# A change to a kernel

A Trainium2 kernel in raw Bass. Each change is traced through the code before it is run; then its result is given, and at the end why.

## The inputs

From the reference program:

~~~python
kernel_name = 'mk_cond_seq_d2_seqx_r4_5d80af'
~~~

The reference program's inputs, by name, type and shape:

~~~text
x: float32 [4, 512, 288]
cond_1152: float32 [4, 288]
L0_cond_w_mod: float32 [288, 1728]
L0_cond_b_mod: float32 [1728]
L0_cond_w_qkv: float32 [288, 864]
L0_cond_b_qkv: float32 [864]
L0_cond_g_q: float32 [18]
L0_cond_g_k: float32 [18]
L0_cond_w_proj: float32 [288, 288]
L0_cond_b_proj: float32 [288]
L0_cond_w1: float32 [288, 1152]
L0_cond_b1: float32 [1152]
L0_cond_w2: float32 [1152, 288]
L0_cond_b2: float32 [288]
L1_cond_w_adaln: float32 [288, 1728]
L1_cond_b_adaln: float32 [1728]
L1_cond_w_qkv: float32 [288, 864]
L1_cond_b_qkv: float32 [864]
L1_cond_w_proj: float32 [288, 288]
L1_cond_b_proj: float32 [288]
L1_cond_w_gate: float32 [288, 4]
L1_cond_w1: float32 [4, 288, 1152]
L1_cond_b1: float32 [4, 1152]
L1_cond_w2: float32 [4, 1152, 288]
L1_cond_b2: float32 [4, 288]
~~~

## The kernel

This version passes the check below. Parts that the changes do not touch are left out, as marked.

~~~python
from contextlib import ExitStack
import concourse.bass as bass
from concourse import mybir
F32 = mybir.dt.float32
F32R = mybir.dt.float32r
ALU = mybir.AluOpType
ACT = mybir.ActivationFunctionType
AX = mybir.AxisListType.X
P = 128
B = 4
NB = 512
TB = NB // P
T = B * TB
C = 288
CR = C - 2 * P
NH = 16
HD = C // NH
HG = 4
NG = NH // HG
GC = HG * HD
# ... lines 21 to 26 left out
M_ROW = 3 * HD
def f(ap):
    return ap.bitcast(F32)
PAIRS = [(0, 0), (1, 1), (0, 2), (1, 3), (2, 0), (3, 1), (4, 4)]
# ... lines 31 to 39 stand in the diff
        rounds = B - 2
        self.uses, self.start, n = {}, {}, 0
        for section, uses, times in (
                ("before", self.PREPARED, 1),
                ("first", [u for u in self.BODY if u not in self.OUTPUT], 1),
                ("loop", self.BODY, rounds),
                ("last", [u for u in self.BODY if u not in self.PREPARED], 1),
                ("after", self.OUTPUT, 1)):
            self.uses[section], self.start[section] = uses, n
            n += len(uses) * times
    def at(self, use, where):
        section, b = where
        n = self.start[section] + self.uses[section].index(use)
        turn = n // 2 + 1
        if section == "loop":
            turn = b * (len(self.BODY) // 2) + (turn - len(self.BODY) // 2)
        return n % 2, turn
ORDER = BankOrder()
# ... lines 58 to 64 left out
def setup(nc, sem, sb, pb, L, S, first):
# ... lines 66 to 68 left out
    with ctx:
# ... lines 70 to 168 left out
        def _(dve):
# ... lines 170 to 175 left out
            dve.tensor_copy(pick[:, :, :], S["ident"][0:B, 0:B].unsqueeze(2).to_broadcast([B, B, P])
# ... lines 177 to 193 left out
        def _(pe):
# ... lines 195 to 213 left out
            for v, part in enumerate((0, 1, 3, 4)):
                for k, rows in ((0, P), (1, P), (2, CR)):
                    at = 16 + (3 * v + k) * 4
                    pe.transpose(ps_small[0:rows, 0, at:at + 4],
# ... lines 218 to 228 left out
def attention(nc, sem, sb, pb, L, S):
    l = L["l"]
    head_norm = l == 0
    X, ident = S["X"], S["ident"]
    Wqkv, Wproj, modT, gates = S["Wqkv"], S["Wproj"], S["modT"], S["gates"]
    SCALE = float(HD) ** -0.5
    ctx = ExitStack()
    with ctx:
        def t(name, shape, dt=F32):
            return sb(ctx, f"{name}_a{l}", shape, dt)
# ... lines 239 to 248 left out
        XS = t("XS", [P, 5, NB], F32R)
        qk = t("qk", [P, 2, QKW])
# ... lines 251 to 257 stand in the diff
        QKN = t("QKN", [P, TB, 2 * NG, HD, HG])
        v_in = t("v_in", [P, TB, C])
        V = t("V", [P, TB, NH, HD + 1])
        src = t("src", [GC, 4, NB], F32R)
        zero_row = t("zero_row", [NH, P], F32R)
        STK = [t(f"STK{g}", [KS_ROWS, 2, HG, NB], F32R) for g in range(NG)]
        neg_max = t("neg_max", [P, HG * TB])
# ... lines 265 to 271 stand in the diff
        ps_ring = pb(ctx, f"ps_ring{l}", [P, 3, 512], F32)
        ps_out = pb(ctx, f"ps_out{l}", [P, 512], F32)
# ... lines 274 to 286 left out
        full = [s("full0"), s("full1")]
        free = [s("free0"), s("free1")]
# ... lines 289 to 291 left out
        cen_done = s("cen_done")
# ... lines 293 to 299 left out
        v_done = s("v_done")
# ... lines 301 to 308 left out
        ot_done = s("ot_done")
        rden_done = s("rden_done")
        o_hi = s("o_hi")
        y_gated = s("y_gated")
        x_done = s("x_done")
# ... lines 314 to 318 left out
        SCORES = HG * TB
# ... lines 320 to 324 left out
        def _(pe):
            def fill(use, where):
                k, n = ORDER.at(use, where)
                if not isinstance(n, int) or n > 1:
                    pe.wait_ge(free[k], n - 1)
                return ps_shared[:, k, :], full[k]
            def transposes(use, where, rows, tile):
                ps, filled = fill(use, where)
                for i in range(TB):
                    mm = pe.transpose(ps[0:rows, P * i:P * i + P], tile(i), ident[:, :])
                mm.then_inc(filled, 1)
            def x_transposes(where, nb, uses):
                pe.wait_ge(xn_done, nb * TB + TB)
                for c, (use, rows) in enumerate((("xA", P), ("xB", P), ("xC", CR))):
                    if use in uses:
                        transposes(use, where, rows, lambda i: xn[:, i, P * c:P * c + rows])
            def o_transposes(where):
                for c, (use, rows) in enumerate((("oA", P), ("oB", P), ("oC", CR))):
                    transposes(use, where, rows, lambda i: ON[:, i, P * c:P * c + rows])
            def qk_transposes(where, g):
                for s_, name in enumerate("qk"):
                    transposes(f"{name}{g}", where, GC,
                               lambda i: QKN[:, i, NG * s_ + g, :, :].rearrange("p d j -> p (d j)"))
            def out_transposes(where, b, g):
                pe.wait_ge(ot_done, b * NG + (g + 1))
                transposes(f"o{g}", where, P, lambda i: OT[:, P * i:P * i + P])
            def qkv(where, nb, i):
                if i == 0:
                    pe.wait_ge(xs_hi, nb * 4 + 4)
                    pe.wait_ge(xs_lo, nb * 2 + 2)
                    pe.wait_ge(xs_lo_rest, nb + 1)
                for h in range(2):
                    ps, filled = fill(f"qkv{i}{'ab'[h]}", where)
                    for n, (w, x) in enumerate(PAIRS):
                        r = rows_of(w)
                        mm = pe.matmul(ps[:, 0:HALF], XS[0:r, x, P * i:P * i + P],
# ... lines 361 to 371 stand in the diff
                        mm = pe.matmul(ps[:, 0:C], XS[0:r, x, P * i:P * i + P], Wproj[0:r, w, :],
                                       start=(n == 0), stop=(n == len(PAIRS) - 1))
                    mm.then_inc(filled, 1)
            def max_scores(g, j, i):
                pe.matmul(ps_max[:, (i * HG + j) % 2, :], STK[g][:, 0, j, P * i:P * i + P],
                          STK[g][:, 1, j, :], start=True, stop=True).then_inc(max_full, 1)
            def exp_scores(b, g, n):
                i, j = divmod(n, HG)
                if n >= 3:
                    pe.wait_ge(ring_done, events(b, g) + (n - 2))
                elif n == 1:
                    pe.wait_ge(ring_done, events(b, g))
                elif n == 0 and not (isinstance(b, int) and b == 0 and g == 0):
# ... lines 385 to 387 left out
            def max_rows(n_groups, before):
                pe.wait_ge(max_done, n_groups * SCORES)
                if before is not None:
                    pe.wait_ge(ring_done, before)
                pe.transpose(ps_ring[0:SCORES, SCORES % 3, 0:P], neg_max[:, :], ident[:, :]
                             ).then_inc(ring_full, 1)
            def values(b, g, i):
                for j in range(HG):
                    pe.wait_ge(ring_done, events(b, g) + (HG * i + j + 1))
                    mm = pe.matmul(ps_out[32 * j:32 * j + HD + 1, :], V[:, i, HG * g + j, :],
                                   probs[:, i % 2, j, :], start=(i == 0), stop=(i == TB - 1))
                mm.then_inc(pv_done, 1)
            def batch(section, b):
                where, nb = (section, b), b + 1
                prepares, projects = section != "last", section != "first"
                for g in range(NG):
                    ahead = (g + 1) % NG
                    has_ahead = g < NG - 1 or prepares
                    pe.wait_ge(m_loaded, b * (16 * NG) + (16 * g + 16))
                    for i in range(TB):
                        for j in range(HG):
                            n = HG * i + j
                            exp_scores(b, g, n)
                            if has_ahead:
                                if n == 0:
                                    pe.wait_ge(loaded[ahead],
                                               (nb if ahead == 0 else b) * LOADS + FIRST_LOADS)
# ... lines 415 to 449 stand in the diff
                qkv(before, 0, i)
            pe.wait_ge(qkn_done, TB)
            for g in range(NG - 1):
                qk_transposes(before, g)
            pe.wait_ge(inited, 2)
            pe.wait_ge(loaded[0], FIRST_LOADS)
            for i in range(TB):
                for j in range(HG):
                    if i * HG + j >= 2:
                        pe.wait_ge(max_done, i * HG + j - 1)
                    max_scores(0, j, i)
            max_rows(1, None)
            batch("first", 0)
            with pe.Fori(1, B - 1) as b:
                batch("loop", b)
            batch("last", B - 1)
# ... lines 466 to 472 stand in the diff
                if isinstance(nb, int) and nb <= 1:
                    act.wait_ge(coef_done, nb + 1)
                if isinstance(nb, int) and nb == 1:
                    k, n = ORDER.at("xC", ("before", None))
                    act.wait_ge(full[k], n)
                elif not isinstance(nb, int):
                    act.wait_ge(x_done, nb - 2)
                    act.sem_inc(parted, 1)
                for i in range(TB):
                    one = bass.ds(nb * TB + i, 1)
                    act.activation(xn[:, i:i + 1, :], X[:, one, :], ACT.Identity,
# ... lines 484 to 492 stand in the diff
                    act.activation(XS[:, c, :], xt[:, c, :], ACT.Copy).then_inc(xs_hi, 1)
                k, n = ORDER.at("xC", where)
                act.wait_ge(free[k], n)
                act.activation(XS[0:CR, 4, :], xt_rest[:, :], ACT.Copy).then_inc(xs_hi, 1)
                act.activation(XS[2 * CR:3 * CR, 4, :], xt_rest[:, :], ACT.Copy).then_inc(xs_hi, 1)
            def squares(nb, i):
                if head_norm:
                    if not (isinstance(nb, int) and nb == 0 and i == 0):
                        act.wait_ge(h_var_done, nb * TB + i)
                    act.wait_ge(cen_done, nb * TB + (i + 1))
                    act.activation(qk_sq[:, :], qk_cen[:, i % 2, :], ACT.Square).then_inc(sq_done, 1)
            def qk_hi(where, nb, g):
                first = isinstance(nb, int) and nb == 0
                if g >= 1:
                    act.wait_ge(loaded[g - 1], nb * LOADS + FIRST_LOADS)
                elif not first:
                    act.wait_ge(loaded[NG - 1], (nb - 1) * LOADS + FIRST_LOADS)
                for name in "qk":
                    k, n = ORDER.at(f"{name}{g}", where)
                    act.wait_ge(full[k], n)
# ... lines 513 to 520 left out
            def o_hi_parts(where):
                for c, (use, rows) in enumerate((("oA", P), ("oB", P), ("oC", CR))):
                    k, n = ORDER.at(use, where)
                    act.wait_ge(full[k], n)
                    if c < 2:
                        act.activation(XS[:, c, :], ps_shared[:, k, :], ACT.Copy).then_inc(o_hi, 1)
                    else:
                        for at in (0, 2 * CR):
                            act.activation(XS[at:at + CR, 4, :], ps_shared[0:CR, k, :], ACT.Copy
                                           ).then_inc(o_hi, 1)
            def batch(section, b):
                where, nb = (section, b), b + 1
                prepares, projects = section != "last", section != "first"
                if prepares:
                    normalise(nb)
                for g in range(NG):
                    for i in range(TB):
                        if i >= 2:
                            act.wait_ge(pv_done, b * (NG * TB) + (TB * g + i - 1))
                        for j in range(HG):
                            n = HG * i + j
# ... lines 542 to 563 stand in the diff
            normalise(0)
            x_hi(before)
            for i in range(TB):
                squares(0, i)
            for g in range(NG - 1):
                qk_hi(before, 0, g)
            max_rows(0, 0)
            batch("first", 0)
            with act.Fori(1, B - 1) as b:
                batch("loop", b)
            batch("last", B - 1)
            o_hi_parts(("after", None))
        @block.vector
        def _(dve):
            def coefficients(n, tiles):
                for i in tiles:
# ... lines 580 to 582 left out
                for i in tiles:
                    mv = dve.bn_aggr(mean_var[:, i, :], stats[:, i, :])
                mv.then_inc(mv_done, 1)
            def modulate(where, nb, uses):
                for c, use in enumerate(("xA", "xB", "xC")):
                    if use in uses:
                        k, n = ORDER.at(use, where)
                        dst = xt_rest[:, :] if c == 2 else xt[:, c, :]
                        rows = CR if c == 2 else P
                        dve.wait_ge(full[k], n)
                        dve.sem_inc(parted, 1)
                        dve.tensor_scalar(dst, ps_shared[0:rows, k, :],
                                          modT[0:rows, 1, c, bass.ds(nb, 1)],
                                          modT[0:rows, 0, c, bass.ds(nb, 1)],
                                          ALU.mult, ALU.add).then_inc(free[k], 1)
            def x_lo_rest(nb):
                dve.wait_ge(xs_hi, nb * 4 + 4)
                dve.tensor_tensor(XS[CR:2 * CR, 4, :], xt_rest[:, :], f(XS[0:CR, 4, :]),
                                  ALU.subtract).then_inc(xs_lo_rest, 1)
            def qkv(where, nb, i):
# ... lines 603 to 608 stand in the diff
                                      ALU.add).then_inc(free[ka], 1)
                else:
                    dve.tensor_tensor(
                        QKN[:, i, 0:cut, :, :].rearrange("p g d j -> p g j d"),
                        ps_shared[:, ka, 0:HALF].rearrange("p (g j d) -> p g j d", g=cut, j=HG),
                        bias[:, 0:HALF].rearrange("p (g j d) -> p g j d", g=cut, j=HG),
                        ALU.add).then_inc(free[ka], 1)
                dve.wait_ge(full[kb], nb_)
                rest = QKW - HALF
                if head_norm:
                    dve.tensor_tensor(qk[:, i % 2, HALF:QKW], ps_shared[:, kb, 0:rest],
                                      bias[:, HALF:QKW], ALU.add).then_inc(qk_done, 1)
                else:
                    dve.tensor_tensor(
                        QKN[:, i, cut:2 * NG, :, :].rearrange("p g d j -> p g j d"),
                        ps_shared[:, kb, 0:rest].rearrange("p (g j d) -> p g j d", g=2 * NG - cut, j=HG),
                        bias[:, HALF:QKW].rearrange("p (g j d) -> p g j d", g=2 * NG - cut, j=HG),
                        ALU.add).then_inc(qkn_done, 1)
                if where[0] != "before":
                    dve.wait_ge(v_done, nb)
                dve.tensor_tensor(v_in[:, i, :], ps_shared[:, kb, rest:HALF], bias[:, QKW:3 * C],
                                  ALU.add).then_inc(free[kb], 1)
                if head_norm:
                    n = nb * TB + (i + 1)
                    dve.wait_ge(qk_done, n)
# ... lines 634 to 642 stand in the diff
                if not isinstance(n, int) or n > 1:
                    dve.wait_ge(h_v_done, n - 1)
                dve.wait_ge(sq_done, n)
                dve.reduce_sum(h_var[:, :], qk_sq[:, :].rearrange("p (h d) -> p h d", d=HD),
                               AX).then_inc(h_var_done, 1)
            def head_gain(nb, i):
                dve.wait_ge(cen_scaled, nb * TB + (i + 1))
                for s_ in range(2):
                    gn = dve.tensor_tensor(
                        QKN[:, i, NG * s_:NG * s_ + NG, :, :].rearrange("p g d j -> p g j d"),
                        qk_cen[:, i % 2, C * s_:C * s_ + C].rearrange("p (g j d) -> p g j d", g=NG, j=HG),
                        S["gain"][:, s_, :].unsqueeze(1).unsqueeze(1).to_broadcast([P, NG, HG, HD]),
                        ALU.mult)
                gn.then_inc(qkn_done, 1)
            def qk_lo(where, nb, g):
                for s_, name in enumerate("qk"):
                    k, _ = ORDER.at(f"{name}{g}", where)
                    dve.wait_ge(hi_done, nb * (2 * NG) + (2 * g + s_ + 1))
                    dve.tensor_tensor(src[:, LO_OF[name], :], ps_shared[0:GC, k, :],
                                      f(src[:, HI_OF[name], :]), ALU.subtract).then_inc(free[k], 1)
            def maxima(n, done):
                dve.wait_ge(max_full, done + (n + 1))
                dve.reduce_max(neg_max[:, (n % HG) * TB + n // HG:(n % HG) * TB + n // HG + 1],
                               ps_max[:, n % 2, :], AX, negate=True).then_inc(max_done, 1)
# ... lines 667 to 681 stand in the diff
                    k, _ = ORDER.at(use, where)
                    dve.wait_ge(o_hi, ob * 4 + (c + 1))
                    dve.tensor_tensor(XS[:, 2 + c, :], ps_shared[:, k, :], f(XS[:, c, :]),
                                      ALU.subtract).then_inc(free[k], 1)
                k, _ = ORDER.at("oC", where)
# ... lines 687 to 694 stand in the diff
                                      ALU.add).then_inc(free[k], 1)
            def batch(section, b):
                where, nb = (section, b), b + 1
                prepares, projects = section != "last", section != "first"
                for g in range(NG):
                    for i in range(TB):
# ... lines 701 to 740 stand in the diff
            dve.memset(f(zero_row[:, :]), 0.0)
            dve.memset(f(STK[0][:, 0, :, :]), 0.0)
            dve.memset(f(STK[0][:, 1, :, :]), 1.0).then_inc(inited, 1)
            modulate(before, 0, ("xA", "xB", "xC"))
            x_lo_rest(0)
# ... lines 746 to 750 left out
            for i in range(TB):
                qkv(before, 0, i)
                if head_norm and i >= 1:
                    head_squares(0, i - 1)
                    head_gain(0, i - 1)
            if head_norm:
                head_squares(0, TB - 1)
                head_gain(0, TB - 1)
            for g in range(NG - 1):
                qk_lo(before, 0, g)
            for n in range(SCORES):
                maxima(n, 0)
            batch("first", 0)
            with dve.Fori(1, B - 1) as b:
                batch("loop", b)
# ... lines 766 to 772 stand in the diff
                pool.wait_ge(mv_done, n + 1)
                pool.tensor_scalar(var_eps[:, tiles, :], mean_var[:, tiles, 1:2], EPS, 1.0,
                                   ALU.add, ALU.mult)
                pool.tensor_scalar(neg_mean[:, tiles, :], mean_var[:, tiles, 0:1], -1.0, 1.0,
                                   ALU.mult, ALU.mult).then_inc(ve_done, 1)
                pool.wait_ge(ve_done, n + 1)
                pool.tensor_tensor(rstd[:, tiles, :], var_eps[:, tiles, :],
                                   S["neg_half"][:, tiles].unsqueeze(2), ALU.pow).then_inc(rstd_done, 1)
                pool.wait_ge(rstd_done, n + 1)
                pool.tensor_tensor(neg_mean_rstd[:, tiles, :], neg_mean[:, tiles, :], rstd[:, tiles, :],
                                   ALU.mult).then_inc(coef_done, 1)
# ... lines 784 to 788 left out
            def centre(where, nb, i):
                n = nb * TB + i
                pool.wait_ge(h_mean_done, n + 1)
                if where[0] != "before" or i >= 2:
                    pool.wait_ge(qkn_done, n - 1)
# ... lines 794 to 800 stand in the diff
                pool.wait_ge(h_var_done, n)
                pool.sem_inc(parted, 1)
                pool.tensor_scalar(h_v[:, :], h_var[:, :], 1.0 / HD, EPS, ALU.mult, ALU.add
# ... lines 804 to 808 left out
                pool.tensor_tensor(
                    qk_cen[:, i % 2, :].rearrange("p (h d) -> p h d", d=HD),
                    qk_cen[:, i % 2, :].rearrange("p (h d) -> p h d", d=HD),
                    h_rstd[:, :].unsqueeze(2).to_broadcast([P, 2 * NH, HD]),
                    ALU.mult).then_inc(cen_scaled, 1)
            def copy_v(where, nb):
                k, n = ORDER.at("qkv3b", where)
                pool.wait_ge(free[k], n)
                if where[0] != "before":
                    pool.wait_ge(pv_done, nb * (NG * TB))
                    pool.sem_inc(parted, 1)
                pool.tensor_scalar(V[:, :, :, 0:HD].rearrange("p i h d -> p (i h) d"),
                                   v_in[:, :, :].rearrange("p i (h d) -> p (i h) d", d=HD),
                                   1.0, 1.0, ALU.mult, ALU.mult).then_inc(v_done, 1)
            def add_output(where, ob):
                for i in range(TB):
                    k, n = ORDER.at(f"proj{i}", where)
                    pool.wait_ge(free[k], n)
                pool.sem_inc(parted, 1)
                gate = gates[:, 0, bass.ds(ob, 1), :]
                pool.tensor_tensor(y[:, :, :], y[:, :, :], gate.to_broadcast([P, TB, C]), ALU.mult
                                   ).then_inc(y_gated, 1)
                pool.wait_ge(y_gated, ob + 1)
                pool.sem_inc(parted, 1)
                x_batch = X[:, bass.ds(ob * TB, TB), :]
                pool.tensor_tensor(x_batch, x_batch, y[:, :, :], ALU.add).then_inc(x_done, 1)
            def batch(section, b):
# ... lines 836 to 852 stand in the diff
            coefficients(1, slice(TB, T))
            if head_norm:
                for i in range(TB):
                    centre(("before", None), 0, i)
                    scale_heads(0, i)
            pool.wait_ge(v_ones, 1)
            copy_v(("before", None), 0)
            batch("first", 0)
            with pool.Fori(1, B - 1) as b:
                batch("loop", b)
            batch("last", B - 1)
            add_output(("after", None), B - 1)
        @block.sync
        def _(sp):
            def stacks(where, g):
                for name in "qk":
                    k, n = ORDER.at(f"{name}{g}", where)
                    sp.wait_ge(free[k], n)
                    sp.sem_inc(parted, 1)
                for at, parts in enumerate(PARTS):
                    for s_, part in enumerate(parts):
                        sp.dma_start(f(STK[g][HD * at:HD * at + HD, s_, :, :]), f(src[:, part, :])
                                     ).then_inc(loaded[g], 16)
# ... lines 876 to 880 left out
            def batch(section, b):
                where = (section, b)
# ... lines 883 to 897 stand in the diff
                    sp.wait_ge(inited, 2)
                stacks(("before", None), g)
            max_row(0, 1)
            batch("first", 0)
            with sp.Fori(1, B - 1) as b:
                batch("loop", b)
            batch("last", B - 1)
def mlp(nc, sem, sb, pb, L, S):
# ... lines 906 to 908 left out
    with ctx:
        def t(name, shape, dt=F32):
            return sb(ctx, f"{name}_m{l}", shape, dt)
# ... lines 912 to 971 left out
        x_done = s("x_done")
# ... lines 973 to 975 left out
        NPIECES = 3 + len(RUNS)
        PIECE_DMAS = [1, 1, 3, 1, 1, 1]
        def arrived(e, n):
            slot = n % 2
            before = sum(PIECE_DMAS[m] for m in range(NPIECES) if m % 2 == slot) * e
            return slot, 16 * (before + sum(PIECE_DMAS[m] for m in range(n + 1) if m % 2 == slot))
        block = ctx.enter_context(nc.Block())
        @block.sync
        def _(sp):
            for e in range(E):
                w1, w2 = L["w1"][e], L["w2"][e]
                for n in range(NPIECES):
# ... lines 988 to 992 left out
                    elif n == 2:
# ... lines 994 to 1001 left out
            if L["out"] is not None:
                for b in range(B):
                    sp.wait_ge(x_done, ((E - 1) * B + b + 1) * TB)
# ... lines 1005 to 1030 left out
        def _(pool):
            def coefficients(nb):
# ... lines 1033 to 1035 left out
                pool.tensor_scalar(var_eps[:, :, :], mean_var[:, :, 1:2], EPS, 1.0, ALU.add, ALU.mult)
                pool.tensor_scalar(neg_mean[:, :, :], mean_var[:, :, 0:1], -1.0, 1.0, ALU.mult, ALU.mult
                                   ).then_inc(ve_done, 1)
                pool.wait_ge(ve_done, nb + 1)
                pool.tensor_tensor(rstd[:, :, :], var_eps[:, :, :],
                                   S["neg_half"][:, 0:TB].unsqueeze(2), ALU.pow).then_inc(rstd_done, 1)
                pool.wait_ge(rstd_done, nb + 1)
                pool.tensor_tensor(neg_mean_rstd[:, :, :], neg_mean[:, :, :], rstd[:, :, :],
                                   ALU.mult).then_inc(coef_done, 1)
# ... lines 1045 to 1054 left out
            for e in range(1, E):
                if e >= 2:
                    pool.wait_ge(y_full, (e - 1) * B * TB)
                for n in range(NPIECES):
                    split_piece(pool, e, n, lambda hi, src: pool.tensor_scalar(hi, src, 1.0, 1.0, ALU.mult, ALU.mult))
        @block.scalar
        def _(act):
# ... lines 1062 to 1068 left out
            def x_hi(b):
                cols = slice(NB * b, NB * b + NB)
                for c in range(2):
                    act.wait_ge(ln_free, LN_USES * b + c + 1)
                    act.activation(XS[:, c, cols], xt[:, c, :], ACT.Copy).then_inc(xs_hi, 1)
                act.wait_ge(ln_free, LN_USES * b + 3)
                act.activation(XS[0:CR, 4, cols], xt_rest[:, :], ACT.Copy).then_inc(xs_hi, 1)
                act.activation(XS[2 * CR:3 * CR, 4, cols], xt_rest[:, :], ACT.Copy).then_inc(xs_hi, 1)
# ... lines 1077 to 1088 left out
            x_hi(0)
            for b in range(B):
# ... lines 1091 to 1093 left out
                for c in range(NHC):
                    gelu(b, 0, c)
                    if c == 2 and b + 1 < B:
                        x_hi(b + 1)
# ... lines 1098 to 1102 left out
        def _(dve):
# ... lines 1104 to 1118 left out
            def modulated(b):
# ... lines 1120 to 1123 left out
                for c, rows in enumerate((P, P, CR)):
                    dst = xt_rest[:, :] if c == 2 else xt[:, c, :]
                    dve.wait_ge(ln_full, LN_USES * b + c + 1)
                    dve.tensor_scalar(dst, ps_ln[0:rows, :], modT[0:rows, 3, c, b:b + 1],
                                      modT[0:rows, 2, c, b:b + 1], ALU.mult, ALU.add
# ... lines 1129 to 1133 left out
            def route(b):
# ... lines 1135 to 1142 left out
                for e in range(4):
# ... lines 1144 to 1146 left out
                    step = dve.tensor_scalar(rank[:, :, e], beats[:, n, :], sign, start, ALU.mult, ALU.add)
# ... lines 1148 to 1154 left out
                dve.tensor_tensor(shifted[:, :, :], logits[:, :, :],
                                  best[:, :].unsqueeze(2).to_broadcast([P, TB, 4]), ALU.subtract
                                  ).then_inc(shifted_done, 1)
                dve.wait_ge(ex_done, b + 1)
                link(dve.scalar_tensor_tensor(out=picked[:, :, :], in0=rank[:, :, :], scalar=2.0,
                                              in1=ex[:, :, :], op0=ALU.is_lt, op1=ALU.mult))
# ... lines 1161 to 1180 left out
            def accumulate(i, e, b):
# ... lines 1182 to 1185 left out
                for k in range(TB):
                    dve.wait_ge(y_free, i * TB + (k + 1))
                    dve.sem_inc(parted, 1)
                    dve.tensor_tensor(y[:, k:k + 1, :], y[:, k:k + 1, :], gates[:, 1, bass.ds(b, 1), :],
                                      ALU.mult).then_inc(y_gated, 1)
                for k in range(TB):
# ... lines 1192 to 1194 left out
                    if E > 1:
                        dve.scalar_tensor_tensor(out=x_tile, in0=y[:, k:k + 1, :],
                                                 scalar=cw[:, bass.ds(b * TB + k, 1), e:e + 1],
                                                 in1=x_tile, op0=ALU.mult, op1=ALU.add
                                                 ).then_inc(x_done, 1)
                    else:
                        dve.tensor_tensor(x_tile, x_tile, y[:, k:k + 1, :], ALU.add).then_inc(x_done, 1)
# ... lines 1202 to 1223 left out
        def _(pe):
            def x_transposes(b):
                pe.wait_ge(xn_done, TB * b + TB)
                for c, rows in enumerate((P, P, CR)):
                    n = LN_USES * b + c
                    if n >= 1:
                        pe.wait_ge(ln_free, n)
                    for i in range(TB):
                        mm = pe.transpose(ps_ln[0:rows, P * i:P * i + P],
                                          xn[:, i, P * c:P * c + rows], ident[:, :])
                    mm.then_inc(ln_full, 1)
# ... lines 1235 to 1238 left out
            def route_logits(b):
                if E > 1:
                    pe.wait_ge(ln_free, LN_USES * b + 3)
                    for i in range(TB):
                        at = P * (TB * b + i)
# ... lines 1244 to 1370 left out
~~~

## The check

Each version is built for the chip and then run in the instruction-level simulator with its race detector on. The run must end, and the outputs must be finite and agree with the reference within bounds. A version can fail by a data race, a semaphore race, a deadlock, NaN or inf, wrong values, a read of memory that it has not written, or a refusal by the build. The simulator fills memory that was never written with NaN and refuses most reads of bytes that still belong to an earlier tile.

## Change 1, to the kernel above

~~~diff
--- before.py
+++ after.py
@@ -31,9 +31,9 @@
 def rows_of(plane):
     return 96 if plane == 4 else P
 class BankOrder:
-    BODY = (["q3", "k3", "xA", "xB", "xC", "oA", "oB", "oC", "proj0", "proj1", "proj2", "proj3"]
-            + ["qkv0a", "qkv0b", "o0", "qkv1a", "qkv1b", "qkv2a", "qkv2b", "o1", "qkv3a", "qkv3b"]
-            + ["q0", "k0", "o2", "q1", "k1", "q2", "k2", "o3"])
+    BODY = (["xA", "xB", "xC", "q3", "k3", "qkv0a", "qkv0b", "qkv1a", "qkv1b"]
+            + ["qkv2a", "qkv2b", "qkv3a", "qkv3b", "oA", "oB", "oC", "o0", "proj0", "proj1", "o1"]
+            + ["q0", "k0", "proj2", "proj3", "o2", "q1", "k1", "q2", "k2", "o3"])
     OUTPUT = ["oA", "oB", "oC", "proj0", "proj1", "proj2", "proj3"]
     PREPARED = [u for u in BODY if u[0] in "xqk" and u not in ("q3", "k3")]
     def __init__(self):
@@ -251,7 +251,7 @@
         qk_cen = t("qk_cen", [P, 2, QKW])
         qk_sq = t("qk_sq", [P, QKW])
         h_sum = t("h_sum", [P, 2 * NH])
-        h_mean = t("h_mean", [P, 2 * NH])
+        h_mean = t("h_mean", [P, TB, 2 * NH])
         h_var = t("h_var", [P, 2 * NH])
         h_v = t("h_v", [P, 2 * NH])
         h_rstd = t("h_rstd", [P, 2 * NH])
@@ -265,7 +265,7 @@
         neg_max_rows = t("neg_max_rows", [HG * TB, P], F32R)
         probs = t("probs", [P, 2, HG, NB])
         OT = t("OT", [P, NB])
-        rden = t("rden", [P, TB, HG])
+        rden = t("rden", [P, NG, TB, HG])
         ON = t("ON", [P, TB, C])
         ps_shared = pb(ctx, f"ps_shared{l}", [P, 2, 512], F32)
         ps_max = pb(ctx, f"ps_max{l}", [P, 2, 512], F32)
@@ -361,11 +361,11 @@
                                        Wqkv[0:r, w, HALF * h:HALF * h + HALF],
                                        start=(n == 0), stop=(n == len(PAIRS) - 1))
                     mm.then_inc(filled, 1)
-            def project(where):
+            def project(where, tiles):
                 for use in ("oA", "oB", "oC"):
                     k, n = ORDER.at(use, where)
                     pe.wait_ge(free[k], n)
-                for i in range(TB):
+                for i in tiles:
                     ps, filled = fill(f"proj{i}", where)
                     for n, (w, x) in enumerate(PAIRS):
                         r = rows_of(w)
@@ -415,35 +415,40 @@
                                 if n >= 2:
                                     pe.wait_ge(max_done, b * (NG * SCORES) + (SCORES * (g + 1) + n - 1))
                                 max_scores(ahead, j, i)
-                        if (g, i) == (0, 0):
+                        if prepares and (g, i) == (0, 0):
+                            x_transposes(where, nb, ("xA", "xB"))
+                        if prepares and (g, i) == (0, 1):
+                            x_transposes(where, nb, ("xC",))
+                        if (g, i) == (0, 2):
                             qk_transposes(where, NG - 1)
-                            if prepares:
-                                x_transposes(where, nb, ("xA", "xB"))
-                        if (g, i) == (0, 1):
-                            if prepares:
-                                x_transposes(where, nb, ("xC",))
-                            if projects:
-                                o_transposes(where)
-                            pe.wait_ge(v_done, b + 1)
-                        if (g, i) == (0, 2) and projects:
-                            project(where)
-                        if (g, i) == (2, 3) and prepares:
+                        if prepares and (g, i) in ((0, 3), (1, 0), (1, 1)):
+                            qkv(where, nb, {(0, 3): 0, (1, 0): 2, (1, 1): 3}[g, i])
+                        if projects and (g, i) == (1, 2):
+                            o_transposes(where)
+                        if (g, i) == (1, 3):
+                            out_transposes(where, b, 0)
+                        if prepares and (g, i) == (2, 2):
                             pe.wait_ge(qkn_done, nb * TB + TB)
                             qk_transposes(where, 0)
-                        if (g, i) == (3, 1) and prepares:
+                        if prepares and (g, i) == (3, 1):
                             qk_transposes(where, 1)
+                        if (g, i) == (0, 1):
+                            pe.wait_ge(v_done, b + 1)
                         if i >= 1:
                             values(b, g, i - 1)
                     if has_ahead:
                         max_rows(b * NG + (g + 2), events(b, g) + (SCORES - 2))
                     values(b, g, TB - 1)
-                    if g < 2 and prepares:
-                        qkv(where, nb, 2 * g)
-                    if g == NG - 1 and prepares:
-                        qk_transposes(where, 2)
-                    out_transposes(where, b, g)
-                    if g < 2 and prepares:
-                        qkv(where, nb, 2 * g + 1)
+                    if g == 0:
+                        if prepares:
+                            qkv(where, nb, 1)
+                        pe.wait_ge(ot_done, b * NG + 1)
+                    else:
+                        if projects and g < NG - 1:
+                            project(where, (2 * g - 2, 2 * g - 1))
+                        if prepares and g == NG - 1:
+                            qk_transposes(where, 2)
+                        out_transposes(where, b, g)
             before, after = ("before", None), ("after", None)
             x_transposes(before, 0, ("xA", "xB", "xC"))
             for i in range(TB):
@@ -466,7 +471,7 @@
             k, n = ORDER.at(f"o{NG - 1}", ("last", B - 1))
             pe.wait_ge(free[k], n)
             o_transposes(after)
-            project(after)
+            project(after, range(TB))
         @block.scalar
         def _(act):
             def normalise(nb):
@@ -484,9 +489,6 @@
                                    bias=neg_mean_rstd[:, one, :], scale=rstd[:, one, :]
                                    ).then_inc(xn_done, 1)
             def x_hi(where):
-                if where[0] == "loop":
-                    k, n = ORDER.at("proj3", where)
-                    act.wait_ge(full[k], n)
                 for c, use in enumerate(("xA", "xB")):
                     k, n = ORDER.at(use, where)
                     act.wait_ge(free[k], n)
@@ -542,22 +544,26 @@
                             act.wait_ge(ring_full, events(b, g) + (n + 1))
                             act.activation(probs[:, i % 2, j, :], ps_ring[:, n % 3, :], ACT.Exp,
                                            scale=SCALE).then_inc(ring_done, 1)
-                        if (g, i) == (0, 0):
+                        if prepares and (g, i) == (0, 1):
+                            x_hi(where)
+                        if (g, i) == (0, 2):
                             qk_hi(where, b, NG - 1)
-                        if (g, i) == (0, 1) and projects:
+                        if prepares and (g, i) == (1, 0):
+                            squares(nb, 1)
+                        if projects and (g, i) == (1, 2):
                             o_hi_parts(where)
-                        if (g, i) == (0, 3) and prepares:
-                            x_hi(where)
-                        if g in (1, 2) and i < 2 and prepares:
-                            squares(nb, 2 * (g - 1) + i)
-                        if (g, i) == (2, 3) and prepares:
+                        if prepares and (g, i) == (1, 3):
+                            squares(nb, 2)
+                        if prepares and (g, i) == (2, 2):
                             qk_hi(where, nb, 0)
-                        if (g, i) == (3, 1) and prepares:
+                        if prepares and (g, i) == (3, 1):
                             qk_hi(where, nb, 1)
                     if g < NG - 1 or prepares:
                         max_rows(events(b, g) + SCORES, b * NG + (g + 1))
                     act.wait_ge(pv_done, b * (NG * TB) + (TB * g + TB))
                     act.activation(OT[:, :], ps_out[:, :], ACT.Copy).then_inc(ot_done, 1)
+                    if g in (0, 1) and prepares:
+                        squares(nb, (0, 3)[g])
                     if g == NG - 1 and prepares:
                         qk_hi(where, nb, 2)
             before = ("before", None)
@@ -603,6 +609,8 @@
                 (ka, na), (kb, nb_) = (ORDER.at(f"qkv{i}{h}", where) for h in "ab")
                 cut = HALF // GC
                 bias = S["bqkv"]
+                if head_norm and (where[0] != "before" or i >= 2):
+                    dve.wait_ge(cen_done, nb * TB + (i - 1))
                 dve.wait_ge(full[ka], na)
                 if head_norm:
                     dve.tensor_tensor(qk[:, i % 2, 0:HALF], ps_shared[:, ka, 0:HALF], bias[:, 0:HALF],
@@ -634,9 +642,7 @@
                     dve.reduce_sum(h_sum[:, :], qk[:, i % 2, :].rearrange("p (h d) -> p h d", d=HD),
                                    AX).then_inc(h_sum_done, 1)
                     dve.wait_ge(h_sum_done, n)
-                    if where[0] != "before" or i > 0:
-                        dve.wait_ge(cen_done, n - 1)
-                    dve.tensor_scalar(h_mean[:, :], h_sum[:, :], 1.0 / HD, None, ALU.mult
+                    dve.tensor_scalar(h_mean[:, i, :], h_sum[:, :], 1.0 / HD, None, ALU.mult
                                       ).then_inc(h_mean_done, 1)
             def head_squares(nb, i):
                 n = nb * TB + (i + 1)
@@ -667,15 +673,12 @@
             def normalise_out(where, b, g):
                 k, n = ORDER.at(f"o{g}", where)
                 ps = ps_shared[:, k, :].rearrange("p (i j r) -> p i j r", i=TB, j=HG)
-                if (where[0], g) == ("last", NG - 1):
-                    before_k, before_n = ORDER.at(f"o{g - 1}", where)
-                    dve.wait_ge(free[before_k], before_n)
                 dve.wait_ge(full[k], n)
-                dve.reciprocal(rden[:, :, :].unsqueeze(3), ps[:, :, :, HD:HD + 1]).then_inc(rden_done, 1)
+                dve.reciprocal(rden[:, g, :, :].unsqueeze(3), ps[:, :, :, HD:HD + 1]).then_inc(rden_done, 1)
                 dve.wait_ge(rden_done, b * NG + (g + 1))
                 dve.tensor_tensor(ON[:, :, GC * g:GC * g + GC].rearrange("p i (j d) -> p i j d", j=HG),
                                   ps[:, :, :, 0:HD],
-                                  rden[:, :, :].unsqueeze(3).to_broadcast([P, TB, HG, HD]),
+                                  rden[:, g, :, :].unsqueeze(3).to_broadcast([P, TB, HG, HD]),
                                   ALU.mult).then_inc(free[k], 1)
             def o_lo_parts(where, ob):
                 for c, use in enumerate(("oA", "oB")):
@@ -687,8 +690,8 @@
                 dve.wait_ge(o_hi, ob * 4 + 4)
                 dve.tensor_tensor(XS[CR:2 * CR, 4, :], ps_shared[0:CR, k, :], f(XS[0:CR, 4, :]),
                                   ALU.subtract).then_inc(free[k], 1)
-            def projected(where):
-                for i in range(TB):
+            def projected(where, tiles):
+                for i in tiles:
                     k, n = ORDER.at(f"proj{i}", where)
                     dve.wait_ge(full[k], n)
                     dve.tensor_tensor(y[:, i, :], ps_shared[:, k, 0:C], S["bproj"][:, :],
@@ -701,40 +704,48 @@
                         if g < NG - 1 or prepares:
                             for j in range(HG):
                                 maxima(HG * i + j, b * (NG * SCORES) + SCORES * (g + 1))
-                        if (g, i) == (0, 0):
+                        if prepares and (g, i) == (0, 0):
+                            modulate(where, nb, ("xA", "xB"))
+                        if prepares and (g, i) == (0, 1):
+                            modulate(where, nb, ("xC",))
+                        if (g, i) == (0, 2):
+                            if prepares:
+                                x_lo_rest(nb)
                             qk_lo(where, b, NG - 1)
-                            if prepares:
-                                modulate(where, nb, ("xA", "xB"))
-                        if (g, i) == (0, 1):
-                            if prepares:
-                                modulate(where, nb, ("xC",))
-                            if projects:
-                                o_lo_parts(where, b - 1)
-                        if (g, i) == (0, 2) and projects:
-                            if section == "last":
-                                dve.wait_ge(x_done, B - 2)
-                            projected(where)
-                        if not prepares:
-                            continue
-                        if (g, i) == (0, 3):
-                            x_lo_rest(nb)
-                        if head_norm and g in (1, 2):
-                            if i < 2:
-                                head_squares(nb, 2 * (g - 1) + i)
-                            elif i == 2:
-                                head_gain(nb, 2 * (g - 1))
-                                head_gain(nb, 2 * (g - 1) + 1)
-                        if (g, i) == (2, 3):
+                        if prepares and (g, i) in ((0, 3), (1, 0), (1, 1)):
+                            qkv(where, nb, {(0, 3): 0, (1, 0): 2, (1, 1): 3}[g, i])
+                        if projects and (g, i) == (1, 2):
+                            o_lo_parts(where, b - 1)
+                        if (g, i) == (1, 3):
+                            normalise_out(where, b, 0)
+                        if prepares and head_norm:
+                            if (g, i) in ((1, 0), (1, 1)):
+                                head_squares(nb, i)
+                            if (g, i) == (1, 2):
+                                head_gain(nb, 0)
+                                head_gain(nb, 1)
+                            if (g, i) == (2, 0):
+                                head_squares(nb, 3)
+                            if (g, i) == (2, 1):
+                                head_gain(nb, 2)
+                                head_gain(nb, 3)
+                        if prepares and (g, i) == (2, 2):
                             qk_lo(where, nb, 0)
-                        if (g, i) == (3, 1):
+                        if prepares and (g, i) == (3, 1):
                             qk_lo(where, nb, 1)
-                    if g < 2 and prepares:
-                        qkv(where, nb, 2 * g)
-                    if g == NG - 1 and prepares:
+                    if g == 0:
+                        if prepares:
+                            qkv(where, nb, 1)
+                        continue
+                    if prepares and head_norm and g == 1:
+                        head_squares(nb, 2)
+                    if projects and g < NG - 1:
+                        if section == "last" and g == 1:
+                            dve.wait_ge(x_done, B - 2)
+                        projected(where, (2 * g - 2, 2 * g - 1))
+                    if prepares and g == NG - 1:
                         qk_lo(where, nb, 2)
                     normalise_out(where, b, g)
-                    if g < 2 and prepares:
-                        qkv(where, nb, 2 * g + 1)
             before, after = ("before", None), ("after", None)
             coefficients(0, range(TB))
             dve.memset(ps_out[:, :], 0.0)
@@ -766,7 +777,7 @@
             batch("last", B - 1)
             o_lo_parts(after, B - 1)
             dve.wait_ge(x_done, B - 1)
-            projected(after)
+            projected(after, range(TB))
         @block.gpsimd
         def _(pool):
             def coefficients(n, tiles):
@@ -794,7 +805,7 @@
                 pool.tensor_tensor(
                     qk_cen[:, i % 2, :].rearrange("p (h d) -> p h d", d=HD),
                     qk[:, i % 2, :].rearrange("p (h d) -> p h d", d=HD),
-                    h_mean[:, :].unsqueeze(2).to_broadcast([P, 2 * NH, HD]),
+                    h_mean[:, i, :].unsqueeze(2).to_broadcast([P, 2 * NH, HD]),
                     ALU.subtract).then_inc(cen_done, 1)
             def scale_heads(nb, i):
                 n = nb * TB + (i + 1)
@@ -836,17 +847,15 @@
                 where, nb = (section, b), b + 1
                 if section != "last":
                     x_lo(nb)
-                if section != "first":
-                    add_output(where, b - 1)
-                if section == "last":
-                    return
-                if head_norm:
-                    for i in range(0, TB, 2):
+                    for i in range(0, TB if head_norm else 0, 2):
                         centre(where, nb, i)
                         centre(where, nb, i + 1)
                         scale_heads(nb, i)
                         scale_heads(nb, i + 1)
-                copy_v(where, nb)
+                if section != "first":
+                    add_output(where, b - 1)
+                if section != "last":
+                    copy_v(where, nb)
             pool.memset(V[:, :, :, :], 1.0).then_inc(v_ones, 1)
             coefficients(0, slice(0, TB))
             x_lo(0)
@@ -883,15 +892,15 @@
                 prepares = section != "last"
                 stacks(where, NG - 1)
                 for g in range(NG):
-                    if g == NG - 1 and prepares:
-                        stacks(where, 1)
+                    if g >= 2 and prepares:
+                        stacks(where, g - 2)
                     if g < NG - 1 or prepares:
                         max_row((g + 1) % NG, events(b, g) + EVENTS)
                     if prepares:
                         sp.dma_start(f(STK[g][M_ROW:M_ROW + 1, 0, :, :]), f(zero_row[:, :])
                                      ).then_inc(loaded[g], 16)
-                        if g >= 2:
-                            stacks(where, 0 if g == 2 else 2)
+                if prepares:
+                    stacks(where, 2)
             sp.wait_ge(inited, 1)
             for g in range(NG - 1):
                 if g == 1:
~~~

### Trace

1. The hunks, in order.
   - BODY is reordered: x, q3/k3, all qkv, oA..oC, o0, proj0/1, o1, q0/k0, proj2/3, o2, q1, k1, q2, k2, o3.
   - `h_mean` gains a TB axis and `rden` an NG axis.
   - `project` and `projected` take tiles.
   - The PE batch is rescheduled; o0 moves to (1,3), and an explicit `ot_done` wait stands at g == 0.
   - `x_hi` loses its proj3 wait, and ACT's squares and hi parts move.
   - DVE: the `cen_done` wait moves to the head of qkv, the "last" `free` wait goes, and the batch is rescheduled.
   - Pool: centre/scale now precede `add_output`.
   - SP: `stacks(0)` now precedes `max_row(3)`.

2. Bank numbers. BODY has 30 uses, PREPARED 17, first 23, last 13. The starts are 0, 17, 40, 100 and 113. The loop starts even, and 30 is even, so `b * 15 + turn - 15` is right with b starting at 1. In the loop: xA 0, xB 1, xC 2, q3 3, k3 4, qkv0a..3b 5-12, oA-oC 13-15, o0 16, proj0/1 17-18, o1 19, q0/k0 20-21, proj2/3 22-23, o2 24, q1..k2 25-28, o3 29.

3. Does PE issue in that order? (0,0) xA xB; (0,1) xC; (0,2) q3 k3; (0,3) qkv0; end of g0 qkv1; (1,0) qkv2; (1,1) qkv3; (1,2) oA oB oC; (1,3) o0; end of g1 proj0, 1, then o1; (2,2) q0 k0; end of g2 proj2, 3, then o2; (3,1) q1 k1; end of g3 q2 k2 o3. It matches exactly. Dropping the absent uses gives the same order in "first" (17..39) and "last" (q3 100, oA 102, o0 105, proj0 106, o1 108, proj2 109, o2 111, o3 112).

4. Does DVE free the banks in that order? modulate xA, xB at (0,0), xC at (0,1), `qk_lo` at (0,2), qkv as on PE, `o_lo_parts` (1,2), normalise_out 0 (1,3), projected before normalise_out at g1 and g2. It matches. proj1 (18) needs o0 (16), freed at (1,3); o1 (19) needs proj0 (17), freed by `projected` first. No cycle.

5. XS is shared by x and o. Can `x_hi` overwrite planes that proj3 still reads, now that its wait is gone? It waits `free[k]` of xA. DVE gave that after `full` of xA, a PE increment behind proj3 of the previous batch. The Trainium skill's TensorE page states that matmuls start and complete in program order, so proj3 is done. Later `o_hi_parts` waits `full` of oA, which PE issues after qkv3. Both directions close.

6. ps_out and OT. At g0 out_transposes left the end of the group. PE's `values(b, 1, 0)` restarts ps_out; `pe.wait_ge(ot_done, b * NG + 1)` holds it until ACT's copy. ACT overwrites OT at the end of g1 after `pv_done`, whose increment in values(b,1,3) is behind the (1,3) transposes. Closed.

7. ON. Batch b's normalise_out 0 writes ON while batch b-1's output is read at (1,2). It waits `full` of o0, PE work after oC. For the reads, PE has waited for `free` of o2 and o3 of b-1 by reusing both banks. In the tail, o3 (112, bank 0) has its explicit wait, and oA (113, bank 1) waits for turn 56, which is o2 (111). Closed.

8. rden. The removed wait guarded o2's multiply against o3's reciprocal in "last". With `rden[:, g, :, :]` these are separate bytes. The same g in the next batch lies behind many PE/DVE handshakes. Shapes stay [P, TB, HG, 1].

9. qk and h_mean. `qkv` at i writes `qk[:, i % 2]` after `cen_done >= nb*4 + i - 1`. For i = 2 that is centre(0), for i = 3 centre(1), for i = 0 of the next batch centre(2) of the last one. All are the previous user of the slot. In "before", i = 0 and 1 need nothing. h_sum is rewritten only after `qk_done >= n`, a DVE completion behind the previous tensor_scalar. h_mean has one slot per tile; a batch later cen_done covers it.

10. Head-norm chain for deadlock, loop nb. Pool centre(0) needs qkv0 (0,3); centre(1) needs qkv1 and qkn_done nb*4. ACT squares(0) at the end of g0, then DVE head_squares(0) at (1,0), after qkv2 whose cen_done wait is centre(0). ACT squares(1) at (1,0) waits h_var nb*4+1, given there. DVE (1,1): h_v_done nb*4+1 from scale(0), sq_done from (1,0). Gains 0, 1 at (1,2) release centre(2), centre(3) (qkn_done +1, +2). squares(2) at (1,3), head_squares(2) at the end of g1, squares(3), head_squares(3) at (2,0), gains at (2,1), and PE wants qkn_done nb*4+4 at (2,2). No backward edge. "Before" is tile by tile; qkv2 wants cen_done 1 and qkv3 2, both met. The layer without head norm skips the guarded waits.

11. Pool order: x_lo, heads, add_output, copy_v. add_output(b-1) needs proj3, freed at the end of g2, after the head work. copy_v(nb) needs pv_done nb*16; PE wants v_done b+1 only at (0,1) of the next batch. DVE writes y at g1; are earlier y reads over? ACT's `x_done >= nb-2` = b-1 covers add_output(b-2) and reaches DVE through xn and PE. In "last" `x_done >= 2`, after it `>= 3`. At b = 1 none exists.

12. SP: does `stacks(0)` before `max_row(3)` deadlock? It waits q0/k0 `free` from (2,2), which depend on max_row(2) issued at g1, on gains, and on `loaded[3]` from the batch's first stacks. None needs max_row(3). STK[0]'s readers at g0 are ahead of the q0 transposes. Its zero row was issued at g0, so the count nb*LOADS+FIRST_LOADS still totals every earlier DMA. stacks(1) before max_row(0) and stacks(2) last remain as before.

13. QKN: q3/k3 of batch b are transposed at (0,2), before qkv0a's `full` lets DVE write QKN for nb, with or without head norm. x_lo_rest (0,2) needs xs_hi from ACT (0,1); PE qkv0 wants it at (0,3). v_in waits v_done nb. Growth is 384 + 192 bytes per partition; the total is not printed in full.

14. Weighing: the riskiest new access is the XS overwrite by `x_hi` without the proj3 wait, closed by `act.wait_ge(free[k], n)` on xA; the next is ps_out reuse, closed by the `ot_done` wait. Every traced count closes, so a pass is forecast, the residual risk being in unprinted lines such as `x_lo`.

Verdict before the run: it passes the check (chance of passing: 88 in 100).

### Result

The version passed the check.

## Why change 1 passed

A near version deadlocked:

~~~text
DeadlockException: Deadlock detected!
simulate(): machine quiescent with 41 timeline(s) still parked — deadlock:
  core 0 I-2481: parked on SemWait { wait: SyncWait { sync_type: semaphore, id: 137, ant_name: Some("h_var_done_a0"), wait_mode: sem_ge_imm, wait_value: Some(7), wait_reg: None }, receive_overhead_ns: 4 }
  core 0 I-3547: parked on SemWait { wait: SyncWait { sync_type: semaphore, id: 149, ant_name: Some("max_full_a0"), wait_mode: sem_ge_imm, wait_value: Some(52), wait_reg: None }, receive_overhead_ns: 7 }
[cut]
~~~

From that version to this one:

~~~diff
--- before.py
+++ after.py
@@ -726,5 +726,4 @@
                                 head_gain(nb, 1)
                             if (g, i) == (2, 0):
-                                head_squares(nb, 2)
                                 head_squares(nb, 3)
                             if (g, i) == (2, 1):
@@ -739,4 +738,6 @@
                             qkv(where, nb, 1)
                         continue
+                    if prepares and head_norm and g == 1:
+                        head_squares(nb, 2)
                     if projects and g < NG - 1:
                         if section == "last" and g == 1:
~~~

The tightest place is the end of group 1. There ACT runs `squares(nb, (0, 3)[g])`, which for tile 3 waits `h_var_done` at `nb * TB + 3`, before any exp of group 2. This version gives that count with `head_squares(nb, 2)` under `g == 1`, before DVE's first group 2 maxima. Its own input is ready: ACT issues `squares(nb, 2)` at (1, 3).

The near version ran it at (2, 0), behind those maxima. With b = 0 and nb = 1, ACT's wait is 4 + 3 = 7, the parked `h_var_done_a0` value. DVE's fourth maximum waits 48 + 3 + 1 = 52, the parked `max_full_a0` value.

PE issues that score after `exp_scores(b, g, n)` with n = 3, which waits `ring_done` at `events(b, g) + 1`, the first group 2 exp. ACT issues it only after `squares(nb, 3)`. So ACT waits on DVE, DVE on PE and PE on ACT. The message prints two of the waits; the PE one is likely, read from the code. The deciding rule is that each engine meets its waits in issue order, so a count must not stand behind work that needs what the waiter issues only after that wait.

On a chip. No chip run of this version is shown, and a pass in the simulator leaves that open.

The trace in hindsight. The forecast was right. Step 10 decided it: it places `head_squares(2)` at the end of g1, before `squares(3)`. Step 10 closes with "No backward edge" yet follows only the head-norm semaphores; it never sets ACT's wait for 7 beside DVE's `max_full` 52 and PE's `ring_done`, the loop that deadlocked the near version. The pass settles that doubt for the simulator. Step 14 leaves `x_lo` open because its lines are left out, and step 13 gives no full space total; the pass settles both for the check.

To carry over. When a software pipeline's stages are moved between engine schedules, place each new wait against the other work of the same slot, such as score maxima and exps, and follow the ring through all three engines as well as the chain's own semaphores.
